# A change to a kernel

A Trainium2 kernel in raw Bass. Each change is traced through the code before it is run; then its result is given, and at the end why.

## The inputs

From the reference program:

~~~python
kernel_name = 'mk_gnn_ffn_d4_gnn_r8_c44b4f'
~~~

The reference program's inputs, by name, type and shape:

~~~text
x: float32 [1250, 512]
src: int32 [40000]
dst: int32 [40000]
edge_weight: float32 [40000]
L0_gnn_Wl0: float32 [512, 512]
L0_gnn_bl0: float32 [512]
L0_gnn_Wr0: float32 [512, 512]
L0_gnn_Wl1: float32 [512, 512]
L0_gnn_bl1: float32 [512]
L0_gnn_Wr1: float32 [512, 512]
L0_ffn_ln1_g: float32 [512]
L0_ffn_ln1_b: float32 [512]
L0_ffn_wq: float32 [512, 512]
L0_ffn_wk: float32 [512, 512]
L0_ffn_wv: float32 [512, 512]
L0_ffn_wo: float32 [512, 512]
L0_ffn_ln2_g: float32 [512]
L0_ffn_ln2_b: float32 [512]
L0_ffn_wr: float32 [512, 64]
L0_ffn_w1: float32 [64, 512, 256]
L0_ffn_b1: float32 [64, 256]
L0_ffn_w2: float32 [64, 256, 512]
L0_ffn_b2: float32 [64, 512]
L1_gnn_weight: float32 [512, 512]
L1_gnn_bias: float32 [512]
L1_ffn_gfc1_w: float32 [512, 512]
L1_ffn_gfc1_b: float32 [512]
L1_ffn_gfc2_w: float32 [8, 512]
L1_ffn_gfc2_b: float32 [8]
L1_ffn_W1: float32 [256, 512]
L1_ffn_b1: float32 [256]
L1_ffn_W2: float32 [512, 256]
L1_ffn_b2: float32 [512]
L1_ffn_ln_g: float32 [512]
L1_ffn_ln_b: float32 [512]
L1_ffn_tv_W1: float32 [8, 256, 512]
L1_ffn_tv_b1: float32 [8, 256]
L1_ffn_tv_W2: float32 [8, 512, 256]
L1_ffn_tv_b2: float32 [8, 512]
L1_ffn_tv_ln_g: float32 [8, 512]
L1_ffn_tv_ln_b: float32 [8, 512]
L2_gnn_W: float32 [3, 512, 512]
L2_gnn_b: float32 [3, 512]
L2_gnn_gamma: float32 [3, 512]
L2_gnn_beta: float32 [3, 512]
L2_ffn_Wr: float32 [512, 8]
L2_ffn_br: float32 [8]
L2_ffn_W1: float32 [8, 512, 512]
L2_ffn_b1: float32 [8, 512]
L2_ffn_W2: float32 [8, 512, 512]
L2_ffn_b2: float32 [8, 512]
L3_gnn_W: float32 [512, 512]
L3_gnn_b: float32 [512]
L3_ffn_ln1_g: float32 [512]
L3_ffn_ln1_b: float32 [512]
L3_ffn_ln2_g: float32 [512]
L3_ffn_ln2_b: float32 [512]
L3_ffn_wq: float32 [512, 512]
L3_ffn_bq: float32 [512]
L3_ffn_wk: float32 [512, 512]
L3_ffn_bk: float32 [512]
L3_ffn_wv: float32 [512, 512]
L3_ffn_bv: float32 [512]
L3_ffn_wo: float32 [512, 512]
L3_ffn_bo: float32 [512]
L3_ffn_router_w: float32 [512, 8]
L3_ffn_router_b: float32 [8]
L3_ffn_w1: float32 [8, 512, 256]
L3_ffn_b1: float32 [8, 256]
L3_ffn_w2: float32 [8, 256, 512]
L3_ffn_b2: float32 [8, 512]
~~~

## The kernel

This version passes the check below. Parts that the changes do not touch are left out, as marked.

~~~python
import concourse.bass as bass
from concourse import mybir
from contextlib import ExitStack, contextmanager
import numpy as np
N = 1250
D = 512
E = 40000
P = 125
T = N // P
C = D // 128
ET = E // P
RUN = 4
# ... lines 13 to 26 left out
class Steps:
    def __init__(self, eng, sem, base=0):
        self.eng, self.sem, self.base, self.n = eng, sem, base, 0
# ... lines 30 to 35 left out
def build_graph(nc, k, CT, WT, src_pt, dst_pt, w_pt, dst_rows, scr_minmax, scr_tab, beside):
    SLOTS = 8
    with ExitStack() as ctx:
        def sb(name, shape, dt=fp32):
            return ctx.enter_context(nc.sbuf_tensor(name, shape, dt))
        def sem(name):
            return ctx.enter_context(k.semaphore(nc, name))
# ... lines 43 to 66 left out
        with nc.Block() as block:
# ... lines 68 to 95 left out
            def _(v):
# ... lines 97 to 144 left out
                v.tensor_scalar(tl[:, 6:7], tf[:, 1:2], float(RUN), 1.0, ALU.mult, ALU.add).then_inc(lens_ready, 1)
# ... lines 146 to 166 left out
        with nc.Block() as block:
# ... lines 168 to 171 left out
            def _(v):
                def onehots(tile, nth, base):
# ... lines 174 to 178 left out
                    v.scalar_tensor_tensor(
# ... lines 180 to 183 left out
                        ALU.is_equal, ALU.mult).then_inc(onehots_ready, 1)
# ... lines 185 to 193 left out
            def _(pe):
                pe.sem_inc(onehots_used, SLOTS)
# ... lines 196 to 227 left out
            def _(act):
                act.sem_inc(window_staged, 2)
                act.sem_inc(parts_out, 4)
# ... lines 231 to 250 left out
class Kit:
    def __init__(self):
        self.names = 0
        self.used_semaphores = []
        self.lasting = None
    def name(self, base):
        self.names += 1
        return f"{base}_{self.names}"
    def gpsimd_dma_semaphore(self, nc, name):
        return self.lasting.enter_context(nc.semaphore(self.name(name)))
    @contextmanager
    def semaphore(self, nc, name):
        with nc.semaphore(name) as s:
            yield s
        self.used_semaphores.append(s)
    def clear_semaphores(self, nc):
        todo, self.used_semaphores = self.used_semaphores, []
        with nc.Block() as block:
            @block.gpsimd
# ... lines 270 to 285 stand in the diff
        def sem(name):
            return ctx.enter_context(k.semaphore(nc, k.name(name)))
        st = k.stats
        mv = sb("mean_var", [P, T, 2])
        sd = sb("std", [P, T])
        rs = sb("rstd", [P, T])
        stats, var_ready, std_ready, inv_ready = sem("stats"), sem("var_ready"), sem("std_ready"), sem("inv_ready")
# ... lines 293 to 299 stand in the diff
                    for i in range(T):
                        v.bn_stats(st[:, i, :], x[:, i, :]).then_inc(stats, 1)
                    v.wait_ge(stats, T)
                for i in range(T):
                    v.bn_aggr(mv[:, i, :], st[:, i, :]).then_inc(stats, 1)
                v.wait_ge(stats, T if have_stats else 2 * T)
                v.tensor_scalar(sd[:, :], mv[:, :, 1], eps, None, ALU.add).then_inc(var_ready, 1)
                v.wait_ge(std_ready, 1)
                v.reciprocal(rs[:, :], sd[:, :]).then_inc(inv_ready, 1)
                v.wait_ge(inv_ready, 1)
                for i in range(T):
                    v.tensor_scalar(xn[:, i, :], x[:, i, :], mv[:, i, 0:1], rs[:, i:i + 1], ALU.subtract, ALU.mult)\
                        .then_inc(rows_ready, 1)
            @block.scalar
            def _(act):
                act.wait_ge(var_ready, 1)
                act.activation(sd[:, :], sd[:, :], ACT.Sqrt).then_inc(std_ready, 1)
                if xT is not None:
                    copy_transposed(act, k, xT, transposed, copied, affine)
            if xT is not None:
                @block.tensor
                def _(pe):
                    transpose_rows(pe, k, xn, transposed, copied, rows_ready)
def transpose_rows(pe, k, xn, transposed, copied, rows_ready=None):
    g = 0
    for c0, cn in CH:
# ... lines 326 to 335 left out
def copy_transposed(act, k, xT, transposed, copied, affine=None):
    g = 0
    for c0, cn in CH:
        for c in range(C):
            act.wait_ge(transposed, g + 1)
            if affine is None:
                act.activation(xT[:, c, c0:c0 + cn], k.ps[:, g % 8, 0:cn], ACT.Copy).then_inc(copied, 1)
            else:
                act.activation(xT[:, c, c0:c0 + cn], k.ps[:, g % 8, 0:cn], ACT.Identity,
                               bias=affine[1][:, c:c + 1], scale=affine[0][:, c:c + 1]).then_inc(copied, 1)
            g += 1
def transpose_only(nc, k, xn, xT, beside=()):
    with k.semaphore(nc, k.name("loaded")) as loaded, k.semaphore(nc, k.name("transposed")) as transposed, \
            k.semaphore(nc, k.name("copied")) as copied:
# ... lines 350 to 357 left out
def load(nc, k, pairs):
    with k.semaphore(nc, k.name("loaded")) as loaded:
        with nc.Block() as block:
            @block.sync
            def _(sp):
                for dst, src in pairs:
                    sp.dma_start(dst, src).then_inc(loaded, 16)
                sp.wait_ge(loaded, 16 * len(pairs))
def stats_behind(v, k, x, i, done):
    if i:
        v.wait_ge(done, i)
        v.bn_stats(k.stats[:, i - 1, :], x[:, i - 1, :])
def rows_product(nc, k, terms, bias, finish, stats_of=None, biased=None):
    (engine, take), = finish.items()
    with k.semaphore(nc, k.name("summed")) as summed, k.semaphore(nc, k.name("taken")) as taken, \
            k.semaphore(nc, k.name("bias_added")) as bias_added:
        with nc.Block() as block:
# ... lines 375 to 383 left out
            def takes(eng):
                for i in range(T):
                    eng.wait_ge(summed, i + 1)
                    psum = k.ps[0:P, i % 8, :]
                    if bias is not None:
                        eng.tensor_tensor(biased[:, i % 2, :], psum, bias[:, :], ALU.add).then_inc(bias_added, 1)
# ... lines 390 to 400 left out
def columns_product(nc, k, terms, mchunks, take, reuse=None, beside=(), vector=None):
    with k.semaphore(nc, k.name("summed")) as summed, k.semaphore(nc, k.name("taken")) as taken, \
            k.semaphore(nc, k.name("loaded")) as loaded:
# ... lines 404 to 437 left out
def split(nc, k, pairs):
    with k.semaphore(nc, k.name("hi")) as hi_done:
# ... lines 440 to 456 left out
    S = T * D // N
    return view[:, :, :].rearrange("p t d -> p (t d)")[:, 0:S * N].rearrange("p (s n) -> p s n", s=S)
def linear_split(nc, k, lhsT, w, bias, y, matrix=None, beside=()):
    with ExitStack() as ctx:
        def sem(name):
            return ctx.enter_context(k.semaphore(nc, k.name(name)))
        summed, y_hi, taken, loaded = sem("summed"), sem("y_hi"), sem("taken"), sem("loaded")
# ... lines 464 to 470 left out
        with nc.Block() as block:
            @block.sync
            def _(sp):
# ... lines 474 to 480 left out
                for dst, src in beside:
                    sp.dma_start(dst, src).then_inc(loaded, 16)
                if beside:
                    sp.wait_ge(loaded, 16 * len(beside))
# ... lines 485 to 494 left out
            def _(act):
                for i in range(T):
# ... lines 497 to 499 left out
                    act.wait_ge(summed if bias is None else bias_added, i + 1)
                    act.activation(y[0][:, i, :], full(i), ACT.Copy).then_inc(y_hi, 1)
            @block.vector
            def _(v):
                for i in range(T):
# ... lines 505 to 508 left out
                    if bias is not None:
                        v.wait_ge(summed, i + 1)
                        v.tensor_tensor(full(i), k.ps[0:P, i % 8, :], bias[0][:, :], ALU.add).then_inc(bias_added, 1)
# ... lines 512 to 514 left out
def values(nc, k, x1, wraw, braw, V):
    with ExitStack() as ctx:
        def sb(name, shape, dt=fp32):
            return ctx.enter_context(nc.sbuf_tensor(k.name(name), shape, dt))
        wp = sb("wv_hi", [128, C, D], f32r), sb("wv_lo", [128, C, D], f32r)
        terms, parts = three_terms(x1, wp, C), [(wraw, *wp)]
# ... lines 521 to 525 left out
        split(nc, k, parts)
        if braw is not None:
            with nc.Block() as block:
                @block.vector
# ... lines 530 to 538 stand in the diff
            return ctx.enter_context(nc.sbuf_tensor(k.name(name), shape, dt))
        def sem(name):
            return ctx.enter_context(k.semaphore(nc, k.name(name)))
        def pair(name, shape):
            return sb(name + "_hi", shape, f32r), sb(name + "_lo", shape, f32r)
        wraw = room(128, (C, 128))
        wph, wpl = pair("w", [128, C, 128])
        bias = b_qk is not None
        bcol = sb("b_cols", [128, 2])
        LOADS = 32 if bias else 16
        Q1, Q2 = sb("Q_hi_twice", [128, 2, N], f32r), sb("Q_lo_max", [DH + 1, 2, N], f32r)
        K1, K2 = sb("K_hi_lo", [128, 2, N], f32r), sb("K_hi_one", [DH + 1, 2, N], f32r)
        VH, VL = pair("V", [P, T, 128])
        PT = spare(P, (2, N))
# ... lines 553 to 565 stand in the diff
        ROW = (SQ, SQ + 1, ST + 2)
        def three(pe, out, l, r, start, stop):
            pe.matmul(out, l[0], r[0], start=start, stop=False)
            pe.matmul(out, l[0], r[1], start=False, stop=False)
            return pe.matmul(out, l[1], r[0], start=False, stop=stop)
        def schedule(eng, tiles, between):
            first, second = range(HALF), range(HALF, T)
            tiles(0, 0, first, True, True)
            with eng.Fori(0, H // 2 - 1) as i:
                for j in range(2):
                    tiles(i * 2 + j, j, second, True, True)
                    between(i * 2 + j, j, bass.ds(i, 1), True, True)
                    tiles(i * 2 + (j + 1), 1 - j, first, True, True)
            tiles(H - 2, 0, second, True, False)
            between(H - 2, 0, slice(H // 2 - 1, H // 2), True, False)
            tiles(H - 1, 1, first, False, False)
            tiles(H - 1, 1, second, False, False)
            between(H - 1, 1, slice(H // 2 - 1, H // 2), False, False)
        with nc.Block() as block:
            @block.sync
            def _(sp):
                def load_weights(h, wait):
                    sp.wait_ge(w_split, wait)
                    sp.dma_start(wraw[:, :, :], w_qk[bass.ds(h, 1)].rearrange("o p c n -> p (o c) n"))\
# ... lines 590 to 598 stand in the diff
                pe.sem_inc(lo_done, 2)
                pe.wait_ge(ones_set, 5)
                def project(h, between=lambda: None, row=None):
                    pe.wait_ge(w_split, h + 2)
                    for n, (c0, cn) in enumerate(CH):
                        if row is not None and ST + n == ROW[2]:
                            pe.wait_ge(row_hi, row)
                        o = ps[:, ST + n, 0:cn]
                        for c in range(C):
                            mm = three(pe, o, (wph[:, c, :], wpl[:, c, :]), [x[:, c, c0:c0 + cn] for x in x1],
# ... lines 609 to 634 left out
                def rest_times_v(h, t):
                    pe.wait_ge(p_lo, h * T + (t + 3))
# ... lines 637 to 648 left out
                def tiles(h, j, those, has_next, has_second):
                    for t in those:
                        for n in range(3):
                            if t == 0:
                                ready = h * 9 + (12 + 3 * n) if has_next else H * 9
                                pe.wait_ge(qk_hi, ready)
                                pe.wait_ge(qk_lo, ready)
                                pe.wait_ge(row_hi, h * 3 + (n + 1))
                            score_t(h, j, t, n)
                            if has_next and n < 2:
                                score(h + 1, 1 - j, 3 * t + n)
                        if t == 1:
                            pe.wait_ge(ctx_out, h * 3 + 1)
                            pe.wait_ge(v_in, h * 2 + 2)
                        for n in range(3):
                            if t:
                                times_v(h, t - 1, n)
                            if has_next and n == 0:
                                score(h + 1, 1 - j, 3 * t + 2)
                        if t >= 2:
                            rest_times_v(h, t - 2)
                def between(h, j, chunk, has_next, has_second):
                    for n in range(3):
                        times_v(h, T - 1, n)
                    rest_times_v(h, T - 2)
                    if has_next:
                        pe.wait_ge(p_out, h * 30 + 30)
                        minus_max(h + 1)
                    rest_times_v(h, T - 1)
                    if has_second:
                        project(h + 2, row=h * 3 + 6)
# ... lines 680 to 693 left out
            def _(act):
                act.sem_inc(ctx_out, 1)
# ... lines 696 to 704 left out
                def take_projections(h, j):
                    bq, bk = bcol[0:DH, j:j + 1], bcol[DH:128, j:j + 1]
                    for n, (c0, cn) in enumerate(CH):
                        act.wait_ge(proj_done, h * 3 + (n + 1))
                        rounded(Q1[0:DH, j, c0:c0 + cn], ps[0:DH, ST + n, 0:cn], bq).then_inc(qk_hi, 1)
                        rounded(K1[0:DH, j, c0:c0 + cn], ps[DH:128, ST + n, 0:cn], bk).then_inc(qk_hi, 1)
                        rounded(K2[0:DH, j, c0:c0 + cn], ps[DH:128, ST + n, 0:cn], bk).then_inc(qk_hi, 1)
                def take_row(h, j):
                    for n, (c0, cn) in enumerate(CH):
                        act.wait_ge(row_done, h * 3 + (n + 1))
                        m = cn // P
                        act.activation(Q2[DH:DH + 1, j, c0:c0 + cn].rearrange("p (m q) -> p m q", m=m),
                                       ps[0:1, ROW[n], 0:m * (P + 1)].rearrange("p (m q) -> p m q", m=m)[:, :, 0:P],
                                       ACT.Copy).then_inc(row_hi, 1)
                def tiles(h, j, those, has_next, has_second):
                    for t in those:
                        act.wait_ge(pv_done, h * T + (max(t - 1, 0) + 1))
                        act.wait_ge(p_lo, h * T + (t + 1))
                        for n, (c0, cn) in enumerate(CH):
                            act.wait_ge(st_done, h * 30 + (3 * t + n + 1))
                            act.activation(PH[:, t % 2, c0:c0 + cn], ps[0:P, ST + n, 0:cn], ACT.Exp,
                                           scale=SCALE).then_inc(p_hi, 1)
                            act.activation(PT[:, t % 2, c0:c0 + cn], ps[0:P, ST + n, 0:cn], ACT.Exp,
                                           scale=SCALE).then_inc(p_out, 1)
# ... lines 729 to 735 stand in the diff
                    if has_next:
# ... lines 737 to 742 stand in the diff
                take_row(0, 0)
                schedule(act, tiles, between)
# ... lines 745 to 762 stand in the diff
                v.memset(VL[:, :, DH:128].bitcast(fp32), 0.0).then_inc(ones_set, 1)
                v.tensor_copy(eye[:, :], k.ident[0:P, 0:P + 1]).then_inc(ones_set, 1)
                def rest(out, psum, hi, b):
                    if bias:
                        return v.scalar_tensor_tensor(out, psum, b, hi, ALU.add, ALU.subtract)
                    return v.tensor_tensor(out, psum, hi, ALU.subtract)
                def take_projections(h, j):
                    bq, bk = bcol[0:DH, j:j + 1], bcol[DH:128, j:j + 1]
                    for n, (c0, cn) in enumerate(CH):
                        v.wait_ge(qk_hi, h * 9 + (3 * n + 3))
                        rest(K1[DH:128, j, c0:c0 + cn], ps[DH:128, ST + n, 0:cn],
                             K1[0:DH, j, c0:c0 + cn].bitcast(fp32), bk).then_inc(qk_lo, 1)
                        rest(Q2[0:DH, j, c0:c0 + cn], ps[0:DH, ST + n, 0:cn],
                             Q1[0:DH, j, c0:c0 + cn].bitcast(fp32), bq).then_inc(qk_lo, 1)
# ... lines 777 to 779 left out
                        else:
                            v.tensor_copy(Q1[DH:128, j, c0:c0 + cn], ps[0:DH, ST + n, 0:cn]).then_inc(qk_lo, 1)
# ... lines 782 to 785 left out
                def take_v(h):
                    v.tensor_copy(VH[:, :, 0:DH], Vall[:, :, bass.ds(h * DH, DH)]).then_inc(v_in, 1)
                    v.wait_ge(v_in, h * 2 + 1)
                    v.tensor_tensor(VL[:, :, 0:DH], Vall[:, :, bass.ds(h * DH, DH)], VH[:, :, 0:DH].bitcast(fp32),
# ... lines 790 to 795 left out
                            .then_inc(s_out, 1)
                def negate(h):
                    v.wait_ge(s_out, h * 30 + 30)
# ... lines 799 to 819 stand in the diff
                    if has_next:
                        negate(h + 1)
                        v.wait_ge(lo_done, h * T + (T + 2))
# ... lines 823 to 829 stand in the diff
                split_lo(1)
                for t in range(T):
                    maxima(0, t)
# ... lines 833 to 840 stand in the diff
            return ctx.enter_context(nc.sbuf_tensor(k.name(name), shape, dt))
        def sem(name):
            return ctx.enter_context(k.semaphore(nc, k.name(name)))
# ... lines 844 to 857 left out
        spare = sb("spare", [P, 2, T])
# ... lines 859 to 1032 left out
def experts(nc, k, r, rows_in, E_, F, R, tiles, func, w1, b1, w2, affine, buf, ybuf, dynamic, room=None, residual=None):
    FC = F // 128
    EPG = 2 if tiles == 1 else 1
    RING = 4
    ROUNDS = E_ // (RING * EPG)
    with ExitStack() as ctx:
        def sb(name, shape, dt=fp32):
            return ctx.enter_context(nc.sbuf_tensor(k.name(name), shape, dt))
        def sem(name):
            return ctx.enter_context(k.semaphore(nc, k.name(name)))
# ... lines 1043 to 1053 left out
        stored = [k.gpsimd_dma_semaphore(nc, "stored") for _ in range(2)]
# ... lines 1055 to 1069 left out
        def run(eng, body, after=None):
# ... lines 1071 to 1075 left out
        def run_ahead(eng, ahead, body, after=None):
# ... lines 1077 to 1100 left out
        with nc.Block() as block:
# ... lines 1102 to 1110 left out
            def _(pool):
# ... lines 1112 to 1117 left out
                def store(i, u, g):
                    for s in range(2):
                        pool.wait_ge(y_out[s], u + 2)
                        pool.dma_start(ybuf[rows_of(u, s), :], yb[:, s, :]).then_inc(stored[s], 16)
                    for s in range(2):
                        pool.wait_ge(stored[s], u * 16 + 16)
                        pool.sem_inc(yb_free[s], 1)
                run(pool, store)
            @block.tensor
            def _(pe):
                for g in range(RING):
                    pe.sem_inc(w_used[g], 1)
                for s in range(2):
                    pe.sem_inc(turned[s], 1)
                    pe.sem_inc(xT_out[s], 1)
# ... lines 1133 to 1162 left out
            def _(act):
# ... lines 1164 to 1174 left out
                def hidden(i, u, g):
                    for s in range(2):
                        act.wait_ge(h_done[s], u + 1)
                        for m in range(FC):
                            act.activation(hT[:, s, m, :], ps[:, 4 * s + 1, R * m:R * m + R], func,
                                           bias=b1s[:, g * EPG + second(s), m:m + 1]).then_inc(h_out[s], 1)
# ... lines 1181 to 1192 left out
            def _(v):
                v.sem_inc(y_out[0], 1)
                v.sem_inc(y_out[1], 1)
                if residual is not None:
                    x, res = residual
                    v.tensor_tensor(x[:, :, :], x[:, :, :], res[:, :, :], ALU.add)
                def affine_rows(u, parity, used):
                    for s in range(2):
# ... lines 1201 to 1204 left out
                        else:
                            for c in range(C):
                                last = v.tensor_scalar(xbT[:, s, parity, c, :], ps[:, 4 * s, R * c:R * c + R],
                                                       affine[0][:, c:c + 1], affine[1][:, c:c + 1], ALU.mult,
                                                       ALU.add)
                            last.then_inc(xT_out[s], 1)
# ... lines 1211 to 1216 left out
def combine(nc, k, r, x, b2, ybuf, E_, out=None):
    with ExitStack() as ctx:
        Y = ctx.enter_context(nc.sbuf_tensor(k.name("Y"), [P, 4, D], fp32))
        got = [k.gpsimd_dma_semaphore(nc, "got") for _ in range(4)]
        used, summed, taken, stored = (ctx.enter_context(k.semaphore(nc, k.name(n)))
                                       for n in ("y_used", "summed", "taken", "stored"))
        K_ = r.topk
        with nc.Block() as block:
            if out is not None:
                @block.sync
                def _(sp):
                    for t in range(T):
                        sp.wait_ge(used, K_ * (t + 1))
# ... lines 1230 to 1232 left out
            def _(pool):
                for n in range(K_ * T):
                    t, c = n // K_, n % K_
                    if n >= 4:
                        pool.wait_ge(used, n - 3)
# ... lines 1238 to 1248 left out
            def _(v):
                for t in range(T):
# ... lines 1251 to 1253 left out
                    for c in range(K_):
                        n = t * K_ + c
                        v.wait_ge(got[n % 4], 16 * (n // 4 + 1))
                        v.scalar_tensor_tensor(x[:, t, :], Y[:, n % 4, :], r.gate[:, c, t:t + 1], x[:, t, :],
                                               ALU.mult, ALU.add).then_inc(used, 1)
                        v.wait_ge(used, n + 1)
class Routing:
    def __init__(self, nc, k, ctx, E_, topk, cap):
        self.topk = topk
        blocks = None if cap else E_ + N // (2 * P) - 1
        self.max_blocks = blocks
        self.rows = E_ * cap if cap else blocks * 2 * P
        self.spare0 = self.rows
        self.put = ctx.enter_context(nc.sbuf_tensor(k.name("put"), [P, 2, T], u32))
        self.get = ctx.enter_context(nc.sbuf_tensor(k.name("get"), [P, 2, T], u32))
        self.gate = ctx.enter_context(nc.sbuf_tensor(k.name("gate"), [P, 2, T], fp32))
# ... lines 1270 to 1277 stand in the diff
        self.used += size
        assert self.used <= self.flat.shape[1]
        return piece if len(shape) == 1 else piece.rearrange("p (a b) -> p a b", a=shape[0])
def rowtiles(ap):
    return ap.rearrange("(t p) n -> p t n", p=P)
def kchunks(ap):
    return ap.rearrange("(c p) n -> p c n", p=128)
def row(ap):
    return ap.rearrange("(o n) -> o n", o=1)
def pair_of(nc, k, ctx, name, shape):
    return [ctx.enter_context(nc.sbuf_tensor(k.name(name + part), shape, f32r)) for part in ("_hi", "_lo")]
def l0_gnn(nc, k, a, x, matrix):
    with ExitStack() as ctx:
        def sb(name, shape):
            return ctx.enter_context(nc.sbuf_tensor(k.name(name), shape, fp32))
        hT = sb("hT", [128, C, N])
        wl, wr, bl = sb("wl", [128, C, D]), sb("wr", [128, C, D]), sb("bl", [P, D])
        biased = sb("biased", [P, 2, D])
        G, u = pair_of(nc, k, ctx, "G", [P, T, N]), pair_of(nc, k, ctx, "u", [P, T, D])
        def weights(l):
            return [(wl[:, :, :], kchunks(a[f"L0_gnn_Wl{l}T"])), (wr[:, :, :], kchunks(a[f"L0_gnn_Wr{l}T"])),
                    (bl[:, :], a[f"L0_gnn_bl{l}"].partition_broadcast(P))]
        norm_rows(nc, k, x, x, hT, beside=weights(0))
        linear_split(nc, k, hT, wl, None, u, (matrix, G, matrix_slabs(x)))
        rows_product(nc, k, three_terms(G, u, T) + [(hT, wr, C)], bl, relu_rows(x), biased=biased)
        transpose_only(nc, k, x, hT, beside=weights(1))
        linear_split(nc, k, hT, wl, None, u, beside=in_two(x, rowtiles(a["x"])))
        rows_product(nc, k, three_terms(G, u, T) + [(hT, wr, C)], bl, add_relu(x), x, biased)
def relu_rows(x):
# ... lines 1307 to 1321 stand in the diff
            room = Room(Gf)
            ctxT, Vplace = room(128, (C, N)), room(128, (T, D))
# ... lines 1324 to 1339 stand in the diff
        norm_rows(nc, k, res, yn, xnT, (g2, b2), have_stats=True,
                  beside=in_two(x, rowtiles(x_spill)) + [(b2r[:, :], a[pre + "b2"]), (wr[:, :, :], kchunks(a[pre + ("router_w" if bias else "wr")]))]
                  + ([(br[:, :], row(a[pre + "router_b"]))] if bias else []))
        r = Routing(nc, k, ctx, E_, 2, cap)
        route(nc, k, xnT, wr, br[:, :] if bias else None, E_, 2, cap, keep_last, r)
        R = 78 if cap == 78 else P
        experts(nc, k, r, yn, E_, F, R, 1 if R == cap else 2, func, a[pre + "w1_p"], a[pre + "b1_p"], a[pre + "w2"],
                (g2, b2), buf, ybuf, False, Room(Gf), (x, res))
        combine(nc, k, r, x, b2r[:, :], ybuf, E_, out)
def graph_layer(nc, k, x, w_dram, b_dram, matrix, inner_bias, finish):
    with ExitStack() as ctx:
        def sb(name, shape):
            return ctx.enter_context(nc.sbuf_tensor(k.name(name), shape, fp32))
        xT, w, b = sb("xT", [128, C, N]), sb("w", [128, C, D]), sb("b", [P, D])
        with nc.sbuf_tensor(k.name("xn"), [P, T, D], fp32) as xn:
            norm_rows(nc, k, x, xn, xT, beside=[(w[:, :, :], kchunks(w_dram)), (b[:, :], b_dram.partition_broadcast(P))])
        G, y = pair_of(nc, k, ctx, "G", [P, T, N]), pair_of(nc, k, ctx, "y", [P, T, D])
        if inner_bias:
            with nc.sbuf_tensor(k.name("slabs"), [P, 1, N], fp32) as slabs, \
                    nc.sbuf_tensor(k.name("biased"), [P, 2, D], fp32) as biased:
# ... lines 1360 to 1365 left out
def l2_gnn(nc, k, a, x, matrix):
    with ExitStack() as ctx:
        def sb(name, shape):
            return ctx.enter_context(nc.sbuf_tensor(k.name(name), shape, fp32))
        def sem(name):
            return ctx.enter_context(k.semaphore(nc, k.name(name)))
        xT, w = sb("xT", [128, C, N]), sb("w", [128, C, D])
# ... lines 1373 to 1377 left out
        with nc.sbuf_tensor(k.name("xn"), [P, T, D], fp32) as xn:
# ... lines 1379 to 1381 left out
        for l in range(3):
            steps, var_ready, std_ready, scale_ready = sem("steps"), sem("var"), sem("std"), sem("scale_ready")
            linear_split(nc, k, xT, w, None, h, (matrix, G, slabs) if l == 0 else None)
            columns_product(nc, k, three_terms(h, G, T), C, lambda act, m, ch, n, psum:
                            act.activation(xT[:, m, ch[0]:ch[0] + ch[1]], psum, ACT.Identity,
                                           bias=cols[:, 0, l, m:m + 1]),
                            beside=weights(l + 1) if l < 2 else ())
# ... lines 1389 to 1434 left out
def l2_ffn(nc, k, a, x, buf, ybuf):
    E_, F = 8, 512
    with ExitStack() as ctx:
        def sb(c_, name, shape):
            return c_.enter_context(nc.sbuf_tensor(k.name(name), shape, fp32))
        xn, xT = sb(ctx, "xn", [P, T, D]), sb(ctx, "xT", [128, C, N])
        b2r, wr, br = sb(ctx, "b2r", [E_, D]), sb(ctx, "wr", [128, C, E_]), sb(ctx, "br", [1, E_])
        norm_rows(nc, k, x, xn, xT, have_stats=True, beside=[(wr[:, :, :], kchunks(a["L2_ffn_Wr"])), (br[:, :], row(a["L2_ffn_br"])),
                                            (b2r[:, :], a["L2_ffn_b2"])])
# ... lines 1444 to 1447 left out
def l1_ffn(nc, k, a, x):
    E_, F, FC = 8, 256, 2
    with ExitStack() as ctx:
        def sb(c_, name, shape):
            return c_.enter_context(nc.sbuf_tensor(k.name(name), shape, fp32))
        def sem(name):
            return ctx.enter_context(k.semaphore(nc, k.name(name)))
        xn, xT, hT = sb(ctx, "xn", [P, T, D]), sb(ctx, "xT", [128, C, N]), sb(ctx, "hT", [128, FC, N])
        W1m, W2m = sb(ctx, "W1m", [128, C, F]), sb(ctx, "W2m", [128, FC, D])
        biased = sb(ctx, "biased", [P, 2, D])
# ... lines 1458 to 1547 left out
        norm_rows(nc, k, xn, xn, have_stats=True)
# ... lines 1549 to 1556 left out
def finish_graph(nc, k, CT, WT, W, w_spill, ah_spill, mean_spill):
    with ExitStack() as ctx:
        def sb(name, shape):
            return ctx.enter_context(nc.sbuf_tensor(k.name(name), shape, fp32))
        def sem(name):
            return ctx.enter_context(k.semaphore(nc, k.name(name)))
# ... lines 1563 to 1568 left out
        with nc.Block() as block:
# ... lines 1570 to 1616 left out
            def _(v):
# ... lines 1618 to 1624 left out
                v.reciprocal(mc[:, :], cols[:, 2, :]).then_inc(cols_ready, 1)
                v.wait_ge(root_done, 1)
                v.reciprocal(dc[:, :], cols[:, 1, :]).then_inc(cols_ready, 1)
        diag = sb("diag", [P, T, P])
        PIECE = 2
        with nc.Block() as block:
            @block.sync
            def _(sp):
# ... lines 1633 to 1638 left out
                sp.wait_ge(spilled, 32 + 64 * (T // PIECE))
            @block.vector
            def _(v):
# ... lines 1642 to 1648 left out
                for t0 in range(0, T, PIECE):
# ... lines 1650 to 1652 left out
                    v.wait_ge(scaled, t0 + PIECE)
# ... lines 1654 to 1656 left out
                    for t in range(t0, t0 + PIECE):
                        v.tensor_tensor(CT[:, t, :], CT[:, t, :], rc[:, :], ALU.mult).then_inc(averaged, 1)
# ... lines 1659 to 1661 left out
def program(nc, a, out):
    k = Kit()
    with ExitStack() as ctx:
        k.lasting = ctx
        k.ps = ctx.enter_context(nc.psum_tensor("ps", [128, 8, 512], fp32))
        k.stats = ctx.enter_context(nc.sbuf_tensor("row_stats", [P, T, 6], fp32))
# ... lines 1668 to 1672 left out
        x128 = ctx.enter_context(nc.sbuf_tensor("x", [128, T, D], fp32))
        x = x128[0:P]
        start_done = ctx.enter_context(k.semaphore(nc, "start_done"))
        def scratch(name, shape, dt=fp32):
            return nc.dram_tensor(name, shape, dt).ap()
        w_spill, ah_spill, mean_spill = (scratch(n, (N, N)) for n in ("w_spill", "ah_spill", "mean_spill"))
        NB0, NB3 = 64 * 78, 8 * 250
        NB2 = 12 * 250
# ... lines 1681 to 1687 stand in the diff
            load(nc, k, [(k.ident[:, :], a["c_ident"]), (k.tri[:, :], a["c_tri"])])
            with nc.Block() as block:
                @block.vector
                def _(v):
# ... lines 1692 to 1694 left out
            zeros = c2.enter_context(nc.sbuf_tensor("zeros", [128, 2 * D], fp32))
# ... lines 1696 to 1699 left out
            def beside(sp):
                spill_rows(sp, x, rowtiles(a["x"]), start_done)
                n = 32
                for b, rows in ((buf0, NB0), (buf3, NB3), (buf2, NB2)):
# ... lines 1704 to 1709 left out
            CT = c2.enter_context(nc.sbuf_tensor("CT", [P, T, N], fp32))
            WT = c2.enter_context(nc.sbuf_tensor("WT", [P, T, N], fp32))
            build_graph(nc, k, CT, WT, a["src_pt"], a["dst_pt"], a["w_pt"], a["dst_rows"], scr1, scr2, beside)
            W = c2.enter_context(nc.sbuf_tensor("W", [P, T, N], fp32))
            finish_graph(nc, k, CT, WT, W, w_spill, ah_spill, mean_spill)
# ... lines 1715 to 1721 stand in the diff
        k.clear_semaphores(nc)
        l2_gnn(nc, k, a, x, ah_spill)
        k.clear_semaphores(nc)
        l2_ffn(nc, k, a, x, buf2, buf2)
# ... lines 1726 to 1732 stand in the diff
    def heads(w):
        return w.reshape(C, 128, 8, 64).transpose(2, 1, 0, 3)
    def columns(b):
        return b.reshape(-1, 128).T
# ... lines 1737 to 1750 left out
    for pre, names in (("L0_ffn_", ("wv", "wo", "wr", "w2", "b2")),
                       ("L3_ffn_", ("wv", "wo", "bo", "bv", "router_w", "router_b", "w2", "b2"))):
# ... lines 1753 to 1788 left out
~~~

## The check

Each version is built for the chip and then run in the instruction-level simulator with its race detector on. The run must end, and the outputs must be finite and agree with the reference within bounds. A version can fail by a data race, a semaphore race, a deadlock, NaN or inf, wrong values, a read of memory that it has not written, or a refusal by the build. The simulator fills memory that was never written with NaN and refuses most reads of bytes that still belong to an earlier tile. The race detector takes semaphore waits and drains, with what follows from them, as order. Queue order serves between TensorE's matmuls and transposes, except in the row-tile case below; on another engine it does not order a compute instruction's write after an earlier compute instruction's read, whatever the distance. It also counts as data races, when nothing orders them, two engines on one PSUM bank and 32-partition quadrant, reads included; two matmuls from different row tiles of one tiling mode into one bank and quadrant; and two Pool instructions in which different Q7 cores both read or both write the same 16 partitions, the cores being counted from each operand's start partition. A wait on an engine's compute instruction covers its earlier compute instructions. Most reads of SBUF or PSUM bytes last written under another tensor's name are refused, padding included.

## Change 1, to the kernel above

~~~diff
--- before.py
+++ after.py
@@ -270,16 +270,18 @@
             def _(pool):
                 for s in todo:
                     pool.sem_clear(s)
-def loads_beside(block, sem, pairs):
+def loads_beside(block, sem, pairs, later=()):
     if pairs:
         @block.sync
         def _(sp):
+            for dst, src, done in later:
+                sp.dma_start(dst, src).then_inc(done, 16)
             for dst, src in pairs:
                 sp.dma_start(dst, src).then_inc(sem, 16)
             sp.wait_ge(sem, 16 * len(pairs))
 def in_two(dst, src):
     return [(dst[0:120], src[0:120]), (dst[120:P], src[120:P])]
-def norm_rows(nc, k, x, xn, xT=None, affine=None, eps=1e-5, beside=(), have_stats=False):
+def norm_rows(nc, k, x, xn, xT=None, affine=None, eps=1e-5, beside=(), have_stats=False, later=()):
     with ExitStack() as ctx:
         def sb(name, shape, dt=fp32):
             return ctx.enter_context(nc.sbuf_tensor(k.name(name), shape, dt))
@@ -293,7 +295,7 @@
         rows_ready, transposed, copied = sem("rows_ready"), sem("transposed"), sem("copied")
         loaded = sem("loaded")
         with nc.Block() as block:
-            loads_beside(block, loaded, beside)
+            loads_beside(block, loaded, beside, later)
             @block.vector
             def _(v):
                 if not have_stats:
@@ -530,9 +532,9 @@
                 def _(v):
                     v.memset(one[:, :, :].bitcast(fp32), 1.0)
         rows_product(nc, k, terms, None, copy_rows(V))
-def attention(nc, k, x1, w_qk, b_qk, Vall, ctxT, room, spare):
+def attention(nc, k, x1, w_qk, b_qk, Vall, ctxT, room, spare, spare_free, late_loads, sums_dram):
     H, DH = 8, 64
-    HALF, PIECE = 5, 250
+    HALF = 5
     SCALE = DH ** -0.5
     with ExitStack() as ctx:
         def sb(name, shape, dt=fp32):
@@ -553,13 +555,15 @@
         PH, PL = pair("probs", [P, 2, N])
         eye = sb("eye_r", [P, P + 1], f32r)
         cu = room(128, (N,))
-        inv = room(DH, (2, PIECE))
+        sums = sb("sums", [P, 2, T])
+        INV = ((0, 600, room(DH, (600,))), (600, N - 600, sb("inv", [DH, N - 600])[:, :]))
         mx, mr, negm = sb("mx", [P, T, 3]), sb("mr", [P, T]), sb("negm", [P, T + 1], f32r)
         w_in, w_hi, w_split, ones_set = sem("w_in"), sem("w_hi"), sem("w_split"), sem("ones_set")
         proj_done, v_in, s_done, row_done = sem("proj_done"), sem("v_in"), sem("s_done"), sem("row_done")
         st_done, pv_done, qk_hi, row_hi = (sem(n) for n in ("st_done", "pv_done", "qk_hi", "row_hi"))
         s_out, p_out, qk_lo, ctx_out = (sem(n) for n in ("s_out", "p_out", "qk_lo", "ctx_out"))
         negm_ready, inv_ready, norm_out = (sem(n) for n in ("negm_ready", "inv_ready", "norm_out"))
+        sums_in, inv_in, late_in, cu_ready = (sem(n) for n in ("sums_in", "inv_in", "late_in", "cu_ready"))
         max_steps, p_hi, p_lo, lo_done = sem("max_steps"), sem("p_hi"), sem("p_lo"), sem("lo_done")
         ps = k.ps
         ACC, ST, SQ = 0, 3, 6
@@ -590,9 +594,28 @@
                         .then_inc(w_in, 16)
                     if bias:
                         sp.dma_start(bcol[:, bass.ds(h % 2, 1)], b_qk[bass.ds(h, 1)].rearrange("o p n -> p (o n)")).then_inc(w_in, 16)
+                def turn_sums(h):
+                    sp.wait_ge(ctx_out, h * 3 + 4)
+                    sp.dma_start(sums_dram[0:1, :], cu[DH:DH + 1, :]).then_inc(sums_in, 16)
+                    sp.wait_ge(sums_in, h * 32 + 16)
+                    sp.dma_start(sums[:, 0, :], sums_dram[0, :].rearrange("(p q) -> p q", p=P)).then_inc(sums_in, 16)
+                    sp.wait_ge(inv_ready, h + 1)
+                    sp.dma_start(sums_dram[1, :].rearrange("(p q) -> p q", p=P), sums[:, 1, :]).then_inc(inv_in, 16)
+                    sp.wait_ge(inv_in, h * 48 + 16)
+                    for c0, cn, inv in INV:
+                        sp.dma_start(inv[:, :], sums_dram[1, c0:c0 + cn].partition_broadcast(DH)).then_inc(inv_in, 16)
                 load_weights(0, 1)
-                with sp.Fori(1, H) as h:
-                    load_weights(h, h + 1)
+                sp.wait_ge(spare_free, 32)
+                for dst, src in late_loads:
+                    sp.dma_start(dst, src).then_inc(late_in, 16)
+                load_weights(1, 2)
+                load_weights(2, 3)
+                with sp.Fori(0, H - 3) as h:
+                    load_weights(h + 3, h + 4)
+                    turn_sums(h)
+                with sp.Fori(H - 3, H) as h:
+                    turn_sums(h)
+                sp.wait_ge(late_in, 16 * len(late_loads))
             @block.tensor
             def _(pe):
                 pe.sem_inc(pv_done, 1)
@@ -729,7 +752,7 @@
                         if t == HALF and has_second:
                             split_hi(h + 2, h * 3 + 6)
                 def between(h, j, chunk, has_next, has_second):
-                    act.wait_ge(norm_out, h * HALF + 1)
+                    act.wait_ge(norm_out, h * 2 + 2)
                     act.wait_ge(lo_done, h * T + (T + 2))
                     for n, (c0, cn) in enumerate(CH):
                         act.activation(cu[:, c0:c0 + cn], ps[:, ACC + n, 0:cn], ACT.Copy).then_inc(ctx_out, 1)
@@ -737,6 +760,7 @@
                         take_row(h + 1, 1 - j)
                     if has_second:
                         take_projections(h + 2, j)
+                act.wait_ge(spare_free, 32)
                 for h in range(2):
                     split_hi(h, 3 if h else None)
                     take_projections(h, h)
@@ -745,18 +769,33 @@
             @block.gpsimd
             def _(pool):
                 pool.sem_inc(p_lo, 2)
+                pool.sem_inc(norm_out, 2)
                 def remainder(h, t):
                     pool.wait_ge(p_out, h * 30 + (3 * t + 3))
                     pool.wait_ge(lo_done, h * T + (t + 1))
                     pool.tensor_tensor(PL[:, t % 2, :], PT[:, t % 2, :], PH[:, t % 2, :].bitcast(fp32), ALU.subtract)\
                         .then_inc(p_lo, 1)
-                with pool.Fori(0, H) as h:
-                    for t in range(T):
+                def normalise(h, j, chunk, so_far):
+                    pool.wait_ge(p_lo, so_far)
+                    pool.wait_ge(inv_in, h * 48 + 48)
+                    pool.sem_inc(cu_ready, 1)
+                    for c0, cn, inv in INV:
+                        pool.tensor_tensor(ctxT[DH * j:DH * j + DH, chunk, c0:c0 + cn].rearrange("p o n -> p (o n)"),
+                                           cu[0:DH, c0:c0 + cn], inv[:, :], ALU.mult).then_inc(norm_out, 1)
+                    pool.wait_ge(norm_out, h * 2 + 4)
+                last = []
+                def tiles(h, j, those, has_next, has_second):
+                    for t in those:
                         remainder(h, t)
+                        if last and t == HALF - 1:
+                            normalise(*last[0], h * T + (HALF + 2))
+                def between(h, j, chunk, has_next, has_second):
+                    last[:] = [(h, j, chunk)]
+                schedule(pool, tiles, between)
+                normalise(*last[0], H * T + 2)
             @block.vector
             def _(v):
                 v.sem_inc(w_split, 1)
-                v.sem_inc(norm_out, 1)
                 v.memset(K2[DH:DH + 1, :, :].bitcast(fp32), 1.0).then_inc(ones_set, 1)
                 v.memset(negm[:, :].bitcast(fp32), 0.0).then_inc(ones_set, 1)
                 v.memset(VH[:, :, DH:128].bitcast(fp32), 1.0).then_inc(ones_set, 1)
@@ -799,21 +838,16 @@
                     v.tensor_reduce(mr[:, :], mx[:, :, :], AX.X, ALU.max).then_inc(max_steps, 1)
                     v.wait_ge(max_steps, h + 1)
                     v.tensor_scalar(negm[:, 0:T], mr[:, :], -1.0, None, ALU.mult).then_inc(negm_ready, 1)
-                def finish(h, j, chunk, m):
-                    if m == 0:
-                        v.wait_ge(ctx_out, h * 3 + 4)
-                    c0 = PIECE * m
-                    v.reciprocal(inv[:, m % 2, :], cu[DH:128, c0:c0 + PIECE]).then_inc(inv_ready, 1)
-                    v.wait_ge(inv_ready, h * HALF + (m + 1))
-                    v.tensor_tensor(ctxT[DH * j:DH * j + DH, chunk, c0:c0 + PIECE].rearrange("p o n -> p (o n)"),
-                                    cu[0:DH, c0:c0 + PIECE], inv[:, m % 2, :], ALU.mult).then_inc(norm_out, 1)
+                def invert(h):
+                    v.wait_ge(sums_in, h * 32 + 32)
+                    v.reciprocal(sums[:, 1, :], sums[:, 0, :]).then_inc(inv_ready, 1)
                 last = []
                 def tiles(h, j, those, has_next, has_second):
                     for t in those:
                         if has_next:
                             maxima(h + 1, t)
-                        if last and t < HALF:
-                            finish(*last[0], t)
+                        if last and t == 2:
+                            invert(*last[0])
                         if t == HALF and has_second:
                             split_lo(h + 2)
                 def between(h, j, chunk, has_next, has_second):
@@ -823,7 +857,7 @@
                         take_v(h + 1)
                     if has_second:
                         take_projections(h + 2, j)
-                    last[:] = [(h, j, chunk)]
+                    last[:] = [(h,)]
                 take_v(0)
                 split_lo(0)
                 take_projections(0, 0)
@@ -833,8 +867,7 @@
                 negate(0)
                 take_projections(1, 1)
                 schedule(v, tiles, between)
-                for m in range(HALF):
-                    finish(*last[0], m)
+                invert(*last[0])
 def route(nc, k, yT, wr, br, E_, topk, cap, keep_last, r):
     with ExitStack() as ctx:
         def sb(name, shape, dt=fp32):
@@ -1270,8 +1303,8 @@
         self.gateT = ctx.enter_context(nc.sbuf_tensor(k.name("gateT"), [E_, N], fp32))
         self.tab = ctx.enter_context(nc.sbuf_tensor(k.name("tab"), [1, 2, E_], i32))
 class Room:
-    def __init__(self, tile):
-        self.flat, self.used = tile[:, :, :].rearrange("p a b -> p (a b)"), 0
+    def __init__(self, tile, used=0):
+        self.flat, self.used = tile[:, :, :].rearrange("p a b -> p (a b)"), used
     def __call__(self, partitions, shape):
         size = int(np.prod(shape))
         piece = self.flat[0:partitions, self.used:self.used + size]
@@ -1307,15 +1340,17 @@
     return {"vector": lambda v, i, total: v.tensor_scalar(x[:, i, :], total, 0.0, None, ALU.max)}
 def add_relu(x):
     return {"vector": lambda v, i, psum: v.scalar_tensor_tensor(x[:, i, :], psum, 0.0, x[:, i, :], ALU.max, ALU.add)}
-def transformer(nc, k, a, x128, pre, E_, F, cap, func, keep_last, buf, ybuf, x_spill, out=None):
+def transformer(nc, k, a, x128, pre, E_, F, cap, func, keep_last, buf, ybuf, x_spill, sums_dram, out=None):
     with ExitStack() as ctx:
         def sb(c_, name, shape):
             return c_.enter_context(nc.sbuf_tensor(k.name(name), shape, fp32))
         x = x128[0:P]
+        x_out = ctx.enter_context(k.semaphore(nc, k.name("x_out")))
         Gf = sb(ctx, "room", [128, T, N])
         res = sb(ctx, "res", [P, T, D])
         g1, b1, g2, b2 = (sb(ctx, n, [128, C]) for n in ("g1", "b1", "g2", "b2"))
-        norm_rows(nc, k, x, res, have_stats=True, beside=in_two(rowtiles(x_spill), x) + [(g1[:, :], a[pre + "ln1_g_c"]), (b1[:, :], a[pre + "ln1_b_c"]),
+        norm_rows(nc, k, x, res, have_stats=True, later=[(to, what, x_out) for to, what in in_two(rowtiles(x_spill), x)],
+                  beside=[(g1[:, :], a[pre + "ln1_g_c"]), (b1[:, :], a[pre + "ln1_b_c"]),
                                          (g2[:, :], a[pre + "ln2_g_c"]), (b2[:, :], a[pre + "ln2_b_c"])])
         bias = pre + "bo" in a
         with ExitStack() as c2:
@@ -1324,16 +1359,18 @@
             wv, bv = Vplace[:, 0:C, :], Vplace[0:1, C:C + 1, :] if bias else None
             pair = pair_of(nc, k, c2, "x", [128, C, N])
             spare = Room(x128)
-            wo, bo, biased = spare(128, (C, D)), spare(P, (1, D))[:, 0, :], sb(c2, "biased", [P, 2, D])
+            wo, bo = spare(128, (C, D)), spare(P, (1, D))[:, 0, :]
+            biased = Room(x128, spare.used)(P, (2, D))
             with ExitStack() as c3:
                 xn = sb(c3, "xn", [P, T, D])
                 norm_rows(nc, k, res, xn, ctxT, (g1, b1),
-                          beside=[(wv, kchunks(a[pre + "wv"])), (wo[:, :, :], kchunks(a[pre + "wo"]))]
-                          + ([(bv[:, 0, :], row(a[pre + "bv"])), (bo[:, :], a[pre + "bo"].partition_broadcast(P))]
-                             if bias else []))
+                          beside=[(wv, kchunks(a[pre + "wv"]))]
+                          + ([(bv[:, 0, :], row(a[pre + "bv"]))] if bias else []))
             split(nc, k, [(ctxT, *pair)])
             values(nc, k, pair, wv, bv, Vplace[0:P])
-            attention(nc, k, pair, a[pre + "wqk"], a[pre + "bqk"] if bias else None, Vplace[0:P], ctxT, room, spare)
+            attention(nc, k, pair, a[pre + "wqk"], a[pre + "bqk"] if bias else None, Vplace[0:P], ctxT, room, spare, x_out,
+                      [(wo[:, :, :], kchunks(a[pre + "wo"]))]
+                      + ([(bo[:, :], a[pre + "bo"].partition_broadcast(P))] if bias else []), sums_dram)
             rows_product(nc, k, [(ctxT, wo, C)], bo if bias else None, add_rows(res), res, biased)
         yn, xnT = sb(ctx, "yn", [P, T, D]), sb(ctx, "xnT", [128, C, N])
         b2r, wr, br = sb(ctx, "b2r", [E_, D]), sb(ctx, "wr", [128, C, E_]), sb(ctx, "br", [1, E_])
@@ -1681,7 +1718,7 @@
         buf0, buf3, buf2 = (scratch("buf0", (NB0 + 2 * N, D)), scratch("buf3", (NB3 + 2 * N, D)),
                             scratch("buf2", (NB2, D)))
         yb0, yb3 = scratch("yb0", (NB0, D)), scratch("yb3", (NB3, D))
-        x_spill = scratch("x_spill", (N, D))
+        x_spill, sums_dram = scratch("x_spill", (N, D)), scratch("sums", (2, N))
         scr1, scr2 = scratch("scr_minmax", (2, ET)), scratch("scr_tab", (NW, 4), i32)
         with ExitStack() as c2:
             k.tri = c2.enter_context(nc.sbuf_tensor("tri", [128, 128], fp32))
@@ -1715,7 +1752,7 @@
         k.clear_semaphores(nc)
         l0_gnn(nc, k, a, x, mean_spill)
         k.clear_semaphores(nc)
-        transformer(nc, k, a, x128, "L0_ffn_", 64, 256, 78, ACT.Gelu_apprx_tanh, False, buf0, yb0, x_spill)
+        transformer(nc, k, a, x128, "L0_ffn_", 64, 256, 78, ACT.Gelu_apprx_tanh, False, buf0, yb0, x_spill, sums_dram)
         k.clear_semaphores(nc)
         graph_layer(nc, k, x, a["L1_gnn_weight"], a["L1_gnn_bias"], w_spill, False, add_rows(x))
         l1_ffn(nc, k, a, x)
@@ -1726,7 +1763,7 @@
         k.clear_semaphores(nc)
         graph_layer(nc, k, x, a["L3_gnn_W"], a["L3_gnn_b"], ah_spill, True, add_relu(x))
         k.clear_semaphores(nc)
-        transformer(nc, k, a, x128, "L3_ffn_", 8, 256, 250, ACT.Gelu, True, buf3, yb3, x_spill, out)
+        transformer(nc, k, a, x128, "L3_ffn_", 8, 256, 250, ACT.Gelu, True, buf3, yb3, x_spill, sums_dram, out)
 def layouts(inputs):
     import numpy as _np
     a = {n: _np.asarray(v) for n, v in inputs.items()}
~~~

### Trace

1. Hunks in order.
- `loads_beside`/`norm_rows`: new `later` DMAs on SP, incrementing their own semaphore, not waited in the block.
- `attention`: new arguments; `inv` becomes `INV` (room piece [64,600], new tensor [64,650]); new `sums` [125,2,10]; new `sums_in`, `inv_in`, `late_in`, `cu_ready`.
- SP: `turn_sums`, late loads of `wo`/`bo`, reordered `load_weights`.
- ACT: `norm_out` wait becomes `h*2+2`; new `spare_free` wait.
- Pool: `normalise`, run through `schedule`.
- Vector: `finish` replaced by `invert`.
- `transformer`: x spill under `x_out`; `biased` moved into `x128`; `sums_dram` [2,N].

2. The x spill. Two DMAs give `x_out` = 32. They read `x128[0:P]`. Who writes `x128` next? `wo`/`bo` loads follow `sp.wait_ge(spare_free, 32)`. `PT = spare(...)` is written by ACT after `act.wait_ge(spare_free, 32)`. The reload from `x_spill` comes after attention, behind the same SP wait. Both orders are closed by explicit waits.

3. Space in `x128` (5120 per partition): `wo` 2048, `bo` 512, so `biased` covers 2560..3584 and `PT` 2560..5060. They overlap, but `biased` is used only in the later `rows_product` block, under the same tensor name, and is written before it is read. Room `Gf` (12500): ctxT 5000, Vplace 5120, wraw 512, cu 1250, inv 600 = 12482, inside the assert. SBUF: `biased` frees 4096 bytes; `inv` and `sums` add 2600 + 80, a net decrease.

4. SP chain for head h. `ctx_out` starts at 1, three copies per head, so `h*3+4` means `cu` is complete. `sums_in`: h=0 waits 16, vector waits 32; h=7 waits 240 and 256. The second DMA is issued only after the first reached its full 16, so the counts are unambiguous. `inv_in`: h=0 waits 16, pool waits 48; h=7 352 and 384. Head h+1's first increment needs `ctx_out` of h+1, which needs `norm_out` (h+1)*2+2, hence `normalise(h)` past its `inv_in` wait. No later increment can fill an earlier wait.

5. Buffer reuse.
- `cu` rewrite for h+1 against SP's read of row 64: SP read, `sums_in`, `invert`, `inv_ready`, `inv_in`, `normalise`, `norm_out`, ACT. Chained.
- `norm_out`: seed 2, two per head; ACT at h=1 waits 4, both products of head 0; at h=7 waits 16.
- `inv`, `sums`, `sums_dram` rewrites for h+1 all sit behind `ctx_out` of h+1, which follows `normalise(h)`.
- Layout: `(p q)` with p=125, q=10 out and back restores the order of 1250 sums. Row 64 is a ones column of `VH`, as were rows 64..127 used before.

6. Is the seed `pool.sem_inc(norm_out, 2)` ambiguous? ACT's first wait is for 2; the next increments need `ctx_out` 4, which follows that wait. Only the seed meets it. `pool.wait_ge(norm_out, h*2+4)` is met exactly by the two products. `cu_ready` is incremented and never waited in the printed lines; after the L0 transformer it is cleared by `clear_semaphores`.

7. `last` across `Fori`. On pool, `tiles(0,0,first)` has `last` empty. In the loop, j=0: `tiles(2i,0,second)` has no t=4; `between` sets `last`=(2i,0,i); `tiles(2i+1,1,first)` at t=4 normalises 2i. j=1 likewise normalises 2i+1 in `tiles(2i+2,0,first)`. After the loop, `tiles(6,0,second)` does not use the stale `last`; head 6 is normalised in `tiles(7,first)`, head 7 at the end. Vector's `t == 2` also falls in `first` only. Every head is handled once.

8. `so_far`. After `remainder(h',4)`, `p_lo` = 2 + 10h' + 5 = `h*T + HALF + 2`. The final value is 82 = `H*T+2`. Both waits equal the count reached, and they drain the earlier pool instruction.

9. Deadlock? `w_split` is 1 at the start and h+2 after `split_lo(h)`. `load_weights(h, h+1)` waits `split_lo(h-1)`. `load_weights(2,3)` follows `split_lo(1)` in the prologue. `load_weights(h+3, h+4)` needs `split_lo(h+2)`, done at t=5 of head h, before `between(h)`; `turn_sums(h)` follows. `split_hi(h+3)` at t=5 of head h+1 finds its load already issued. `invert(h)` at t=2 of head h+1 needs only `ctx_out`; the earlier `maxima(h+2, 0..2)` need PE tiles 0..2, which need `p_lo` earlier than `normalise`. Pool at t=4 then needs `invert`, which PE can reach. Loads cover heads 0,1,2 and 3..7. No cycle appears.

10. Pool operands in `normalise`. All are SBUF fp32, legal for GpSimd. Inputs `cu[0:64]` and `inv` start at partition 0; the output starts at `DH*j`, so 64 for odd heads. Whether the builder accepts this shift on pool is not decided by printed lines; the Trainium skill ("GPSIMD Engine Reference") has core k owning partitions 16k..16k+15 and gives no refusal rule.

11. The detector's Q7 rule, cores counted from each operand's start. Do different cores write or read the same 16 partitions unordered? The two products of one `normalise` have equal starts: same cores. For j=1, cores 0..3 write partitions 64..127; `remainder` writes `PL` with cores 4..7 on partitions 64..124. The Trainium skill ("GPSIMD Engine Reference") warns that consecutive pool instructions are no barrier between cores. Before: `pool.wait_ge(p_lo, so_far)` closes it. After: `pool.wait_ge(norm_out, h * 2 + 4)` closes it. Reads start at 0 in both instructions. The pair of waits brackets exactly this hazard.

12. `ctxT` writes on pool against earlier readers: `split` read `ctxT` in a previous block. The final `normalise` ends in a wait, and SP ends on `late_in`, so `wo` has landed before `rows_product`. The last `inv` loads are covered by pool's wait for 384.

13. New DMA shapes. `sums[:, 0, :]` has contiguous runs of 10; `partition_broadcast(DH)` repeats only the source. The new `inv` tensor is written by DMA under its own name before the read. `sp.Fori(H-3, H)` mirrors the earlier non-zero start. Register use of pool's `Fori` with more expressions cannot be totalled from the printed lines.

14. Removed waits. `finish` carried `v.wait_ge(ctx_out, h*3+4)`. Did vector depend on it otherwise? Vector's printed PSUM accesses are the ST banks in `take_projections`, behind `qk_hi`; ACT's `cu` copies read banks 0..2. The body of `maxima` is left out. `invert` still follows `ctx_out` transitively through `sums_in`.

15. Weighing. No certain fault was met. The riskiest new access is pool's partition-shifted write of `ctxT`, closed by the `p_lo` and `norm_out` waits around it; next is the unwaited spill, closed by `spare_free` 32. A build refusal remains the main residual risk. The forecast is a pass.

Verdict before the run: it passes the check (chance of passing: 66 in 100).

### Result

The version passed the check. It also gave the right result on a Trainium2 chip.

## Why change 1 passed

A near version failed with a data race:

~~~text
RaceCondition: Serialization hazard (Pool instruction with Q7 core 4 writing SBUF partitions 64-79 then Pool instruction with Q7 core 0 writing SBUF partitions 64-79): the earlier instruction is Pool instruction #34 and engine Pool is only synchronized with Pool instructions through #32 when the current instruction issues; two Q7 cores both reading, or both writing, the same 16 SBUF partitions at the same time can corrupt data and hang the Pool engine (seen on trn2 hardware). Make the Pool engine wait for the earlier instruction's completion before it issues the current one.
Earlier instruction:
[cut]
~~~

From that version to this one:

~~~diff
--- before.py
+++ after.py
@@ -776,5 +776,6 @@
                     pool.tensor_tensor(PL[:, t % 2, :], PT[:, t % 2, :], PH[:, t % 2, :].bitcast(fp32), ALU.subtract)\
                         .then_inc(p_lo, 1)
-                def normalise(h, j, chunk):
+                def normalise(h, j, chunk, so_far):
+                    pool.wait_ge(p_lo, so_far)
                     pool.wait_ge(inv_in, h * 48 + 48)
                     pool.sem_inc(cu_ready, 1)
@@ -782,4 +783,5 @@
                         pool.tensor_tensor(ctxT[DH * j:DH * j + DH, chunk, c0:c0 + cn].rearrange("p o n -> p (o n)"),
                                            cu[0:DH, c0:c0 + cn], inv[:, :], ALU.mult).then_inc(norm_out, 1)
+                    pool.wait_ge(norm_out, h * 2 + 4)
                 last = []
                 def tiles(h, j, those, has_next, has_second):
@@ -787,9 +789,9 @@
                         remainder(h, t)
                         if last and t == HALF - 1:
-                            normalise(*last[0])
+                            normalise(*last[0], h * T + (HALF + 2))
                 def between(h, j, chunk, has_next, has_second):
                     last[:] = [(h, j, chunk)]
                 schedule(pool, tiles, between)
-                normalise(*last[0])
+                normalise(*last[0], H * T + 2)
             @block.vector
             def _(v):
~~~

The weakest place is `normalise` on Pool. For odd heads (j = 1) its output `ctxT[DH * j:DH * j + DH, ...]` starts at partition 64. The check counts Q7 cores from each operand's start partition, so core 0 writes partitions 64-79. `remainder` writes `PL` from partition 0, so there core 4 writes 64-79.

The deciding rule comes from the check and the message: two Pool instructions with different cores writing the same 16 partitions need a wait or an explicit drain between them. The Trainium skill ("GPSIMD Engine Reference") says consecutive Pool instructions are no barrier between cores, though its case is a stale read. On trn2 this has been seen to corrupt data and hang the engine, as the message says; the near version was not run on a chip.

The message has core 4 first and core 0 second, so the pair is likely a `remainder` followed by the first product of an odd head's `normalise`. The near version had only the `inv_in` wait there. `pool.wait_ge(p_lo, so_far)` closes it: after `remainder(h, 4)`, `p_lo` is 2 + 10h + 5, which equals `h * T + (HALF + 2)`; at the end it is 82. `pool.wait_ge(norm_out, h * 2 + 4)` orders the reverse pair, core 0 then core 4; dropping it alone was not run. The original kernel did this multiply on the Vector engine in `finish`, outside the rule.

The trace in hindsight. Step 11 decided it: it named the core 4 against core 0 write on partitions 64 and up, and the two waits around `normalise`; step 8 supplied the `p_lo` counts. Step 10's fixed map of cores to partitions is false for an operand that does not start at partition 0, since the cores are counted from the operand's start. Step 5 rested on the left-out `times_v` for row 64 holding the sums, step 9 on the left-out `split_hi` and `split_lo` for the `w_split` values, and step 14 on the left-out `maxima`. The result settles the doubts of steps 10 and 13: the build accepts the partition-shifted Pool output and Pool's `Fori` with the added expressions, and the chip run gave the right result.

To carry over. When an elementwise instruction is moved to Pool and its output starts at a different partition from its Pool neighbours' outputs, count the Q7 cores from each operand's start and check for a completion wait or an explicit drain both before and after it.
